# A change to a kernel

A Trainium2 kernel in raw Bass. Each change is traced through the code before it is run; then its result is given, and at the end why.

## The inputs

The reference program's inputs, by name, type and shape:

~~~text
x: float32 [8, 100, 256]
ctx_512: float32 [8, 361, 128]
L0_attn_Wk: float32 [256, 256]
L0_attn_bk: float32 [256]
L0_attn_Wv: float32 [256, 1024]
L0_attn_bv: float32 [1024]
L0_attn_Wf: float32 [1024, 256]
L0_attn_bf: float32 [256]
L0_xattn_Wq: float32 [256, 256]
L0_xattn_bq: float32 [256]
L0_xattn_Wk: float32 [128, 256]
L0_xattn_bk: float32 [256]
L0_xattn_Wv: float32 [128, 256]
L0_xattn_bv: float32 [256]
L0_ffn_W_shared: float32 [256, 256]
L0_ffn_b_shared: float32 [256]
L0_ffn_W_experts: float32 [8, 256, 256]
L0_ffn_b_experts: float32 [8, 256]
L0_ffn_W_router: float32 [8, 256]
L0_ffn_b_router: float32 [8]
L1_attn_w_qkv: float32 [768, 256]
L1_attn_w_proj: float32 [256, 256]
L1_attn_b_proj: float32 [256]
L1_xattn_Wq: float32 [256, 256]
L1_xattn_bq: float32 [256]
L1_xattn_Wk: float32 [128, 256]
L1_xattn_bk: float32 [256]
L1_xattn_Wv: float32 [128, 256]
L1_xattn_bv: float32 [256]
L1_xattn_Wo: float32 [256, 256]
L1_xattn_bo: float32 [256]
L1_ffn_centroids: float32 [8, 256]
L1_ffn_routing_bias: float32 [8]
L1_ffn_Wfc_r: float32 [8, 1024, 256]
L1_ffn_Wproj_r: float32 [8, 256, 1024]
L1_ffn_Wfc_sh: float32 [2, 1024, 256]
L1_ffn_Wproj_sh: float32 [2, 256, 1024]
L2_attn_w_qkv: float32 [256, 768]
L2_attn_b_qkv: float32 [768]
L2_attn_w_proj: float32 [256, 256]
L2_attn_b_proj: float32 [256]
L2_xattn_Wq: float32 [256, 1024]
L2_xattn_Wk: float32 [128, 1024]
L2_xattn_Wv: float32 [128, 1024]
L2_xattn_Wo: float32 [1024, 256]
L2_xattn_bo: float32 [256]
L2_ffn_w1_w: float32 [1024, 256]
L2_ffn_w1_s: float32 [1024]
L2_ffn_w2_w: float32 [1024, 256]
L2_ffn_w2_s: float32 [1024]
L2_ffn_h1_w: float32 [1024, 1024]
L2_ffn_h1_s: float32 [1024]
L2_ffn_h2_w: float32 [1024, 1024]
L2_ffn_h2_s: float32 [1024]
L2_ffn_w3_w: float32 [256, 1024]
L2_ffn_w3_s: float32 [256]
L3_attn_Wq: float32 [256, 256]
L3_attn_Wk: float32 [256, 64]
L3_attn_Wv: float32 [256, 64]
L3_attn_Wo: float32 [256, 256]
L3_xattn_Wq: float32 [256, 256]
L3_xattn_Wkv: float32 [512, 128]
L3_xattn_Wo: float32 [256, 256]
L3_ffn_gru_w_ih: float32 [3072, 256]
L3_ffn_gru_w_hh: float32 [3072, 1024]
L3_ffn_expr_w: float32 [1024, 256]
L3_ffn_ctx_w: float32 [1024, 256]
L3_ffn_ctx_b: float32 [1024]
L3_ffn_gate_w: float32 [8, 512, 256]
L3_ffn_up_w: float32 [8, 512, 256]
L3_ffn_down_w: float32 [8, 256, 512]
L3_ffn_shared_gate_w: float32 [512, 256]
L3_ffn_shared_up_w: float32 [512, 256]
L3_ffn_shared_down_w: float32 [256, 512]
~~~

## The kernel

This version passes the check below. Parts that the changes do not touch are left out, as marked.

~~~python
from contextlib import ExitStack, contextmanager
import numpy as np
import concourse.bass as bass
from concourse import mybir
F32 = mybir.dt.float32
I32 = mybir.dt.int32
ACT = mybir.ActivationFunctionType
ALU = mybir.AluOpType
AX = mybir.AxisListType.X
B, S, D, E = 8, 100, 256, 8
T = B * S
P = 128
C = D // P
NK, KR, KC = 361, 121, 3
NKP = KR * KC
CTX = 128
H = 16
HD = D // H
# ... lines 19 to 22 left out
HALF = T // 2
# ... lines 24 to 38 left out
WA, WA_N = packing(
# ... lines 40 to 45 left out
WB, WB_N = packing(
# ... lines 47 to 49 left out
WC, WC_N = packing(
# ... lines 51 to 55 left out
AT_WORK = 21500
# ... lines 57 to 65 left out
KINDS = dict(A=("first", "whole", "mixture", "turned", "cross"), B=("causal", "wide"), C=("band", "cross"))
# ... lines 67 to 72 left out
WB_USED = WB["r_bv"][0]
SMALL_LOADS = 10
PAIR_TILES = (T * 2 + E * (P - 1)) // P
TWO_HALVES = [(0, 0), (1, 0), (0, 1), (1, 1)] + [(f, half) for f in range(2, 8) for half in range(2)]
class Count:
    def __init__(self, eng, sems):
        self.eng, self.sems = eng, sems
        self.before, self.now = dict(d_evac=2, a_evac=2), {}
        self.lap, self.per, self.parity = None, {}, {"d": 0, "a": 0}
    def add(self, key, n=1):
        self.now[key] = self.now.get(key, 0) + n
        return self.now[key]
    def got(self, key):
        return self.now.get(key, 0)
    def value(self, key, n):
        value = self.before.get(key, 0) + n
# ... lines 89 to 92 left out
    def wait(self, key, n):
        self.eng.wait_ge(self.sems[key], self.value(key, n))
# ... lines 95 to 109 left out
def build(nc, dram, out):
    with ExitStack() as ctx:
        def sb(name, shape):
            return ctx.enter_context(nc.sbuf_tensor(name, shape, F32))
# ... lines 114 to 117 left out
        XNT = sb("XNT", [P, C, T])
        const = sb("const_sb", [P, CONST_N])
        arena = sb("arena", [P, ARENA])
# ... lines 121 to 124 left out
        small = sb("small", [S, 16, B, E])
        cent = sb("cent", [P, C * E])
# ... lines 127 to 130 left out
        rbias = sb("rbias", [S, E])
        banks = ctx.enter_context(nc.psum_tensor("banks", [P, 8, 512], F32))
        turned = scratch("turned", (B, D * S))
# ... lines 134 to 152 left out
        h0T = arena[:, AT_WORK:AT_WORK + 6400].rearrange("p (f t) -> p f t", f=8)
# ... lines 154 to 164 left out
        def block_of(at_, *dims):
            n_ = int(np.prod(dims))
            names_ = "abc"[:len(dims)]
            a = arena[:, at_:at_ + n_]
            return a if len(dims) == 1 else a.rearrange("p (%s) -> p %s" % (" ".join(names_), " ".join(names_)), **dict(zip(names_[:-1], dims)))
# ... lines 170 to 172 left out
        up_w = [block_of(a_, 2, 1024) for a_ in up_at[0]]
# ... lines 174 to 176 left out
        down_w = [block_of(a_, 8, D) for a_ in down_at[0]]
# ... lines 178 to 272 left out
        def room(n, start=None):
            nonlocal at
            if start is not None:
                at = start
            a = arena[:, at:at + n]
            at += n
            return a
# ... lines 280 to 289 left out
        mem = dict(A=common(WA_USED))
        here = mem["A"]
        here["ctx"] = room(B * NKP).rearrange("p (b k) -> p b k", b=B)
        here["vX"] = room(2 * KC * 512).rearrange("p (u c n) -> p u c n", u=2, c=KC)
        shared_at = at
        here["kS"] = room(4 * T).rearrange("p (c t) -> p c t", c=4)
        here["vA"] = room(2 * 1024).rearrange("p (u n) -> p u n", u=2)
# ... lines 297 to 303 stand in the diff
        gT = room(2 * S).rearrange("p (g s) -> p g s", g=2)
        f_b4 = room(D)
# ... lines 306 to 316 stand in the diff
        here["ctx"] = room(B * NKP, WB_USED).rearrange("p (b k) -> p b k", b=B)
        vbv = room(D)
        xbo_row = room(D)[0:1]
# ... lines 320 to 359 left out
        sem = {name: ctx.enter_context(nc.semaphore(name)) for name in names}
        block = ctx.enter_context(nc.Block())
        RING = {"d": 4, "a": 6}
        MARK = {}
# ... lines 364 to 370 left out
        def before(table, ph, i, own=0):
# ... lines 372 to 382 left out
        def columns_of(b, n=1):
            return slice(b * S, (b + n) * S)
# ... lines 385 to 388 left out
        def out_lag(kind):
            return 0 if kind == "mixture" else 2 if kind in ("turned", "first") else 1
        def unit_of(key):
            e, k = UNIT[key]
            return banks[:, 6 + e, :], "m_full%d" % e, "m_evac%d" % e, k
        def stored(i):
            return 16 * (i // 2 + 1)
        def drain_units(i, r):
# ... lines 397 to 402 stand in the diff
        def strip(j):
            return slice(32 * j, 32 * j + 32)
# ... lines 405 to 413 left out
        def _(pe):
            n = Count(pe, sem)
            def open_unit(ring):
                n.wait(ring + "_evac", n.got(ring + "_evac") - 1)
                bank = RING[ring] + n.parity[ring]
                n.parity[ring] ^= 1
                return banks[:, bank, :], n.add(ring + "_evac")
            def evacuated(ring, unit=None):
                n.wait(ring + "_evac", n.got(ring + "_evac") if unit is None else unit)
            def full(ring, last):
                last.then_inc(sem[ring + "_full"], 1)
                n.add(ring + "_full")
# ... lines 426 to 431 left out
            def tokens(ring, parts, cols, bias=None):
                u, k = open_unit(ring)
                for i, (a, b) in enumerate(parts):
                    last = nc.tensor.matmul(u[0:S, 0:cols], a, b, start=i == 0, stop=bias is None and i == len(parts) - 1)
                if bias is not None:
                    last = nc.tensor.matmul(u[0:S, 0:cols], ones[0:1, 0:S], bias, start=False, stop=True)
                full(ring, last)
                return k
            passed = {}
            def wait(name, value):
                if passed.get(name, 0) < value:
                    pe.wait_ge(sem[name], value)
                    passed[name] = value
            opened, ring, held = [0, 0], [1], []
            def open_m(*key):
                assert key not in UNIT, key
                e = 1 - held[0] if held else 1 - ring[0]
                ring[0] = e
                if opened[e]:
                    wait("m_evac%d" % e, opened[e])
                opened[e] += 1
                UNIT[key] = e, opened[e]
                return banks[:, 6 + e, :], "m_full%d" % e
            def need(*key):
                _, _, evac, value = unit_of(key)
                wait(evac, value)
# ... lines 458 to 471 left out
            def group_work(ph, i, r):
# ... lines 473 to 528 left out
                if (i, r) == next_at(ph):
                    turn_group(ph, len(KINDS[ph]), 0)
            def drain_unit(m):
                i, q = m // 6, m % 6
                u, full_ = open_m("C", "xw", i, q)
# ... lines 534 to 539 stand in the diff
                nc.tensor.matmul(u[:, 0:NK], w[:, c * P:(c + 1) * P], mem[ph]["ctx"][:, i % B, 0:NK], start=True, stop=True
                                 ).then_inc(sem[full_], 1)
            def values_of(ph, i, half):
                if kind_of(ph, i) == "whole":
                    w, keys = wa("x_wv").rearrange("p (h e) -> p h e", h=H), [slice(*e) for e in EXACT]
                else:
                    w = (wa("y_wv") if ph == "A" else wc("x_wv")).rearrange("p (h e) -> p h e", h=H)[:, :, 0:HD]
# ... lines 547 to 649 left out
                            last = nc.tensor.matmul(banks[0:S, 4 + jj, columns_of(c)], k_, q_, start=True, stop=True, skip_group_check=True)
                last.then_inc(sem["t_full"], 1)
# ... lines 652 to 657 stand in the diff
                for k in range(4):
                    for e in range(2):
# ... lines 660 to 663 left out
                u, full_ = open_m(ph, "sum", i, half)
# ... lines 665 to 709 left out
            def out_product(ph, i):
# ... lines 711 to 724 left out
                elif kind == "first":
                    wait("gelu", 2 * b + 2)
# ... lines 727 to 790 left out
                    nc.tensor.matmul(w[0:EXACT[c][1] - EXACT[c][0], :], mem[ph]["ctx"][:, j % B, slice(*EXACT[c])],
                                     wb("x_wv")[:, 512 * half:512 * half + 512], start=True, stop=True).then_inc(sem[full_], 1)
# ... lines 793 to 811 left out
            def stream(ph):
                for i in range(-3, items_of(ph) + 2):
                    if i == (-1 if ph == "C" else -3):
                        wait("set_done", 1 + "ABC".index(ph))
                    now, then = kind_of(ph, i), kind_of(ph, i + 1)
                    past, later = kind_of(ph, i - 1), kind_of(ph, i + 2)
                    if ph == "A" and later == "whole":
                        wait("l_wa", 32)
                        wait("l_ctxs", 16)
# ... lines 821 to 825 left out
                    for r in range(4):
# ... lines 827 to 845 left out
                        if units[:1] == [0]:
                            wait("l_gru", 16)
                            need(ph, "xT", len(KINDS[ph]), 0, 1)
                        if now == "cross":
# ... lines 850 to 855 stand in the diff
                            keys_of(ph, i + 2, r - 1)
                        if now == "cross":
# ... lines 858 to 892 left out
            def turn_rest(ph):
                wait("ln", norms_before(ph, len(KINDS[ph]), 1) + 1)
# ... lines 895 to 897 left out
            def all_features(ring, parts, half):
                u, k = open_unit(ring)
                for i, (w, x) in enumerate(parts):
                    last = nc.tensor.matmul(u[:, 0:HALF], w, x[:, half * HALF:(half + 1) * HALF],
                                            start=i == 0, stop=i == len(parts) - 1)
                full(ring, last)
                return k
# ... lines 905 to 917 stand in the diff
                return n.value("a_full", k)
            def sort_pairs(stage):
                pe.wait_ge(sem["picked"], stage + 1)
                u, _ = open_unit("d")
# ... lines 922 to 928 left out
            def turn_pairs(stage, t):
# ... lines 930 to 933 left out
                if t >= 2:
                    pe.wait_ge(sem["xt_evac"], stage * PAIR_TILES + t - 1)
# ... lines 936 to 939 left out
            def pairs_ready(stage, t):
                pe.wait_ge(sem["xt_evac"], stage * PAIR_TILES + t + 1)
# ... lines 942 to 954 left out
            def pairs_down(t, k):
                evacuated("a", k)
                pe.wait_ge(sem["l_down%d" % (t % 3)], load_of(0, t))
                u, k = open_unit("d")
                for f in range(8):
                    last = nc.tensor.matmul(u[:, 0:D], pair_h[:, t % 2, f, :], down_w[t % 3][:, f, :], start=f == 0, stop=f == 7)
                full("d", last)
# ... lines 962 to 978 stand in the diff
            RING["a"] = 2
            for t in range(PAIR_TILES + 1):
                if t + 1 < PAIR_TILES:
                    turn_pairs(0, t + 1)
                if t < PAIR_TILES:
# ... lines 984 to 987 left out
            pe.wait_ge(sem["l_up%d" % shared_slot], load_of(0, PAIR_TILES))
            features(up_w[shared_slot], range(16))
            evacuated("a")
            pe.wait_ge(sem["l_down%d" % shared_slot], load_of(0, PAIR_TILES))
            down(h0T, down_w[shared_slot], 8)
            pe.wait_ge(sem["l_wb"], 16 * 4)
            stream("B")
            pe.wait_ge(sem["l_w2"], 32)
            for q, (f, half) in enumerate(TWO_HALVES):
                if q == 2:
                    turn_rest("B")
                all_features("a", [(w1[:, kk, f * P:(f + 1) * P], XNT[:, kk, :]) for kk in range(C)], half)
                all_features("d", [(w2[:, kk, f * P:(f + 1) * P], XNT[:, kk, :]) for kk in range(C)], half)
            evacuated("d")
            MARK["slots"] = []
# ... lines 1003 to 1014 left out
            pe.wait_ge(sem["l_ctxs"], 48)
# ... lines 1016 to 1018 left out
            def token_products(i, w, units):
                rows = min(P, T - i * P)
                for q in range(units):
                    ring = "ad"[q % 2]
# ... lines 1023 to 1060 left out
            def step_of(i, turned):
                pe.wait_ge(sem["h_turned"], turned + 1)
                gates(i, 0, (0, 1, 2, 3), opens=True)
                gates(i, 1, (0, 1), opens=True)
                pe.wait_ge(sem["h_turned"], turned + 2)
# ... lines 1066 to 1131 left out
        def _(act):
# ... lines 1133 to 1139 left out
            def evac(dst, rows, cols, func=ACT.Copy, scale=1.0):
                nc.scalar.activation(dst, like(dst, take()[0:rows, 0:cols]), func, scale=scale).then_inc(sem["a_evac"], 1)
            def taken(*key):
                u, full_, evac_, value = unit_of(key)
                act.wait_ge(sem[full_], value)
                return u, evac_
            def evacuate(dst, rows, cols, *key, func=ACT.Copy, bias=0.0, scale=1.0):
                u, evac_ = taken(*key)
                nc.scalar.activation(dst, u[0:rows, 0:cols], func, bias=bias, scale=scale).then_inc(sem[evac_], 1)
            def group_work(ph, i, r):
                qA = mem[ph].get("qA")
                for s, kind in enumerate(KINDS[ph]):
                    for g in range(2):
# ... lines 1153 to 1157 left out
                        if kind == "band" and (at_, r) == (0, 3):
                            u, evac_ = taken(ph, s, g, "v")
# ... lines 1160 to 1199 left out
                if (i, r) == next_at(ph):
                    for kk in range(C):
                        u, evac_ = taken(ph, "xT", len(KINDS[ph]), 0, kk)
# ... lines 1203 to 1214 left out
            def values_of(ph, i, half):
                lo, hi, rows = ((0, 2, 120), (2, 3, KR))[half]
                u, evac_ = taken(ph, "vX", i, half)
# ... lines 1218 to 1268 left out
            def stream(ph):
                nc.scalar.preload_act_table(ACT.Exp)
                for i in range(-3, items_of(ph) + 2):
                    if i == (-1 if ph == "C" else -3):
                        act.wait_ge(sem["set_done"], 1 + "ABC".index(ph))
                    now, then = kind_of(ph, i), kind_of(ph, i + 1)
# ... lines 1275 to 1279 left out
                    for r in range(4):
# ... lines 1281 to 1292 left out
                        if now == "cross":
                            exponentials(ph, i, 2 * r + 1)
# ... lines 1295 to 1300 stand in the diff
                            nc.scalar.activation(XNT[:, :, columns_of(b)], u[:, 0:2 * S].rearrange("p (c q) -> p c q", c=C), ACT.Copy
                                                 ).then_inc(sem[evac_], 1)
                        if kind_of(ph, i - 2) == "turned" and r == 1:
                            u, evac_ = taken(ph, "oR", i - 2)
                            b = (i - 2) % B
                            nc.scalar.activation(XNT[:, :, columns_of(b)], u[:, 0:2 * S].rearrange("p (c q) -> p c q", c=C), ACT.Copy
                                                 ).then_inc(sem[evac_], 1)
# ... lines 1308 to 1310 left out
                        if past == "first" and r in (1, 2):
                            half = r - 1
                            act.wait_ge(sem["divided"], 2 * (i - 1) + half + 1)
                            for c in range(4 * half, 4 * half + 4):
# ... lines 1315 to 1321 stand in the diff
                            wide_step(ph, i, r, 1)
            evacuate(causalT[:, :], S, S, "A", "causalT")
            stream("A")
            def turned_rest():
                for b in range(4, B):
                    evac(XNT[:, :, b * S:(b + 1) * S], P, 2 * S)
# ... lines 1328 to 1339 stand in the diff
            RING["a"] = 2
            for t in range(PAIR_TILES):
                for half in range(2):
                    evac(pair_h[:, t % 2, 4 * half:4 * half + 4, :].rearrange("p f t -> p (f t)"), P, 512, ACT.Gelu)
            RING["a"] = 6
            features(range(16))
# ... lines 1346 to 1349 left out
            for q, (f, half) in enumerate(TWO_HALVES):
# ... lines 1351 to 1355 left out
                nc.scalar.activation(silu2[:, q % 2, :], u[:, 0:HALF], ACT.Silu, scale=s2[:, 0, f:f + 1]
                                     ).then_inc(sem["a_evac"], 1)
            for i in range(16):
                dst = h1T if i < 8 else h0T
                for half in range(2):
                    u = take()
                    nc.scalar.activation(dst[:, i % 8, half * HALF:(half + 1) * HALF], u[:, 0:HALF], ACT.Gelu,
                                         scale=s2[:, 2 + i // 8, i % 8:i % 8 + 1]).then_inc(sem["a_evac"], 1)
# ... lines 1364 to 1385 left out
            def gated_features(i):
# ... lines 1387 to 1389 left out
                nc.scalar.activation(silu3[:, i % 2, :], u[:, 0:HALF], ACT.Silu).then_inc(sem["a_evac"], 1)
            for i in range(8):
                gated_features(i)
            for t in range(PAIR_TILES):
# ... lines 1394 to 1397 left out
                if t == 14:
                    n.wait("gate_d", n.add("gate_d"))
                    nc.scalar.activation(small[:, 12, :, 0], small[:, 11, :, 0], ACT.Exp).then_inc(sem["gate_e"], 1)
                    n.add("gate_e")
        @block.vector
        def _(dve):
            n = Count(dve, sem)
            steps = [0]
            def step(ins):
                steps[0] += 1
                ins.then_inc(sem["v_step"], 1)
                dve.wait_ge(sem["v_step"], steps[0])
# ... lines 1410 to 1430 left out
            def emptied(last):
                last.then_inc(sem["d_evac"], 1)
            def own():
                n.wait("d_evac", n.got("d_evac"))
            def kernel_rows(u, chunks, width=S):
                return u[:, 0:chunks * width].rearrange("p (k s) -> p k s", k=chunks)
            def evac(dst, rows, cols):
                emptied(nc.vector.tensor_copy(dst, like(dst, take()[0:rows, 0:cols])))
# ... lines 1439 to 1484 left out
            def taken(*key):
                u, full_, evac_, value = unit_of(key)
                dve.wait_ge(sem[full_], value)
                return u, evac_
            def emptied_now(last, *key):
                _, _, evac_, value = unit_of(key)
# ... lines 1491 to 1503 left out
            def rotated(dst, key, scale, shift):
                rotations[0] += 1
                turn_c, turn_s = turn[:, rotations[0] % 2, 0:4 * S], turn[:, rotations[0] % 2, 4 * S:]
                for part, (name, t) in enumerate((("cos", turn_c), ("sin", turn_s))):
                    u, _ = taken(*key, part)
# ... lines 1509 to 1512 left out
            def group_work(ph, i, r):
                for s, kind in enumerate(KINDS[ph]):
                    for g in range(2):
# ... lines 1516 to 1520 left out
                        if kind == "mixture" and (at_, r) == (0, 3):
                            u, _ = taken(ph, s, g, "router")
# ... lines 1523 to 1549 left out
            def lower(ph, i):
                u, evac_ = taken(ph, "top", i)
# ... lines 1552 to 1565 left out
            def divided_half(ph, i, half):
                u, evac_ = taken(ph, "sum", i, half)
                inverse = one_over(ph, u, 0)
                signal(evac_)
                u, evac_ = taken(ph, "pv", i, half)
# ... lines 1571 to 1573 left out
            def divided(ph, i):
                kind, oT = kind_of(ph, i), mem[ph]["oT"]
                if kind == "whole":
                    u, _ = taken(ph, "pv", i)
# ... lines 1578 to 1581 left out
                elif kind != "turned":
                    u, evac_ = taken(ph, "pv", i)
                    inverse = one_over(ph, u, 16)
                    nc.vector.tensor_tensor(oT[:, 0:4 * S], u[:, 0:4 * S], inverse, ALU.mult).then_inc(sem[evac_], 1)
            def add_out(ph, i):
                u, _ = taken(ph, "out", i)
# ... lines 1588 to 1591 left out
            def drain_unit(m):
                i, q = m // 6, m % 6
                u, evac_ = taken("C", "xw", i, q)
                nc.vector.tensor_copy(xw_out[:, i % 2, 512 * q:512 * q + 512], u[:, :]).then_inc(sem[evac_], 1)
            def values_of(ph, i, half):
                whole = kind_of(ph, i) == "whole"
                u, evac_ = taken(ph, "vX", i, half)
# ... lines 1599 to 1605 left out
            def expert_pair(ph, i, j):
                b = i % B
                xs = X[:, b * D:(b + 1) * D]
                u, _ = taken(ph, "expert", i, j)
# ... lines 1610 to 1622 left out
            def own_values(ph, i):
                u, evac_ = taken(ph, "v", i, 0)
                dst = mem[ph]["vC"][0:S, i % 2, :].rearrange("p (h e) -> p h e", h=H)[:, :, 0:HD]
                nc.vector.tensor_tensor(dst, u[0:S, 0:D].rearrange("p (h e) -> p h e", h=H), vbv[0:S].rearrange("p (h e) -> p h e", h=H),
                                        ALU.add).then_inc(sem[evac_], 1)
            def first_values(ph, i, half):
                u, evac_ = taken(ph, "v", i, half)
                nc.vector.tensor_copy(mem[ph]["vA"][0:S, i % 2, 512 * half:512 * half + 512], u[0:S, 0:512]).then_inc(sem[evac_], 1)
            def wide_step(ph, i, r, e):
# ... lines 1632 to 1652 left out
                if 0 <= p + 8 < 8 * B and v_ < 6:
                    c, half = v_ // 2, v_ % 2
                    u_, evac_ = taken(ph, "vW", j, v_)
                    rows = EXACT[c][1] - EXACT[c][0]
                    nc.vector.tensor_copy(vW[0:rows, j % 2, c, 512 * half:512 * half + 512], u_[0:rows, :]).then_inc(sem[evac_], 1)
            def stream(ph):
                for i in range(-3, items_of(ph) + 2):
                    if i == (-1 if ph == "C" else -3):
                        dve.wait_ge(sem["set_done"], 1 + "ABC".index(ph))
                    now, then, past = kind_of(ph, i), kind_of(ph, i + 1), kind_of(ph, i - 1)
# ... lines 1663 to 1665 left out
                    for r in range(4):
# ... lines 1667 to 1698 left out
                        if past == "cross" and r == 1 or past in ("band", "causal", "wide") and r == 2:
                            add_out(ph, i - 1)
# ... lines 1701 to 1706 stand in the diff
                            add_out(ph, i - 2)
                            norm_after(ph, i - 2)
# ... lines 1709 to 1716 stand in the diff
                            wide_step(ph, i, r, 0)
                            wide_step(ph, i, r, 1)
            nc.vector.memset(stats[:, :, :], 0.0).then_inc(sem["d_evac"], 2)
            nc.vector.memset(small[:, :, :, :], 0.0).then_inc(sem["a_evac"], 2)
# ... lines 1721 to 1764 left out
            def pairs_chosen():
                nc.vector.tensor_tensor(chosen[:, 0:B], small[:, 8], small[:, 9], ALU.add).then_inc(sem["picked"], 1)
# ... lines 1767 to 1789 left out
            def shared_rows(then=None, batches=range(B)):
                for b in batches:
                    xs = X[:, b * D:(b + 1) * D]
                    emptied(nc.vector.tensor_tensor(xs, xs, take()[0:S, 0:D], ALU.add))
                    if then is not None:
                        own()
                        then(b)
                own()
            def pair_tiles(stage, between=lambda t: None):
                def turned(t):
                    dve.wait_ge(sem["xt_full"], stage * PAIR_TILES + t + 1)
# ... lines 1801 to 1817 left out
            def pairs_back(stage, then=lambda g: None):
                for g in range(4):
                    dve.wait_ge(sem["l_%s%d" % (("back", "fin")[stage], g)], 64 - 32 * stage)
                    for k in range(2):
                        for b in range(2 * g, 2 * g + 2):
                            xs = X[:, b * D:(b + 1) * D]
                            last = nc.vector.scalar_tensor_tensor(xs, pair_back[:, b, k, :], small[:, 5 + 2 * k, b, 0:1], xs, ALU.mult, ALU.add)
                        step(last)
                    then(g)
            phase_over()
# ... lines 1828 to 1838 stand in the diff
            pick_two(B, small[:, 0], small[:, 1])
# ... lines 1840 to 1850 stand in the diff
            phase_over()
            norm_rest("B")
            n.add("a_evac", -4)
            dve.wait_ge(sem["l_scales"], 16)
            for q, (f, half) in enumerate(TWO_HALVES):
# ... lines 1856 to 1873 left out
            n.wait("a_evac", n.got("a_evac"))
# ... lines 1875 to 2148 left out
        def _(pool):
            steps = [0]
            def step(ins):
                steps[0] += 1
                ins.then_inc(sem["g_step"], 1)
                pool.wait_ge(sem["g_step"], steps[0])
# ... lines 2155 to 2211 left out
            pool.wait_ge(sem["phase"], 1)
# ... lines 2213 to 2219 left out
            pool.wait_ge(sem["l_wb"], 16 * 4)
# ... lines 2221 to 2245 left out
            for t in range(PAIR_TILES):
                pool.wait_ge(sem["y_ready"], PAIR_TILES + t + 1)
# ... lines 2248 to 2252 left out
        def _(sp):
# ... lines 2254 to 2267 left out
            def row_of(name):
                at_, n_ = WA[name]
# ... lines 2270 to 2275 left out
            sp.dma_start(xbv, row_of("r_x_bv").rearrange("o n -> (o n)").partition_broadcast(P)).then_inc(sem["l_small"], 16)
            sp.dma_start(rtb, row_of("r_router").rearrange("o n -> (o n)").partition_broadcast(P)).then_inc(sem["l_small"], 16)
            sp.dma_start(ybv.rearrange("p (h e) -> p h e", h=H),
                         row_of("r_y_bv").rearrange("o (h e) -> (o h) e", h=H)[:, 0:HD].partition_broadcast(P)).then_inc(sem["l_small"], 16)
            sp.dma_start(abv, row_of("r_a_bv").rearrange("o (c p) -> p (o c)", p=P), allow_slow_non_contiguous=True).then_inc(sem["l_small"], 16)
            ctx_rows = dram["ctxT"].rearrange("(b p) k -> p b k", b=B)
            sp.dma_start(mem["A"]["ctx"], ctx_rows).then_inc(sem["l_ctxs"], 16)
# ... lines 2283 to 2286 left out
            sp.dma_start(cent[:, :], dram["centroids"]).then_inc(sem["l_rb"], 16)
            sp.dma_start(rbias[:, :], dram["routing_bias"].partition_broadcast(S)).then_inc(sem["l_rb"], 16)
            turned_rows = turned.rearrange("b (c p s) -> b p c s", c=C, p=P)
            turned_back = turned.rearrange("b (s d) -> b s d", s=S)
            for b in range(B):
                _, _, evac_, value = unit_of(("A", "pv", 3 * B + b))
                sp.wait_ge(sem[evac_], value)
                sp.dma_start(turned_rows[b], XNT[:, :, columns_of(b)]).then_inc(sem["o_turn"], 16)
                sp.wait_ge(sem["o_turn"], 16 * b + 16)
                if b >= 2:
                    _, full_, _, value = unit_of(("A", "oR", 3 * B + b - 2))
                    sp.wait_ge(sem[full_], value)
                sp.dma_start(XN[:, b * D:(b + 1) * D], turned_back[b]).then_inc(sem["turn%d" % (b % 2)], 16)
            fcs = dram["fc"].rearrange("(e p) n -> e p n", e=E1)
# ... lines 2301 to 2319 stand in the diff
            def load_up(stage, t):
                if t == 1 and stage == 0:
                    sp.wait_ge(sem["a_full"], MARK["shared1_up"])
                if t == shared_slot and stage == 1:
                    sp.wait_ge(sem["d_full"], MARK["shared3_up"])
                if t >= 3:
                    sp.wait_ge(sem["da"[stage == 0] + "_full"], MARK["up%d" % stage][t - 3])
                experts = (fcs, gus)[stage]
                sp.dma_start(words(up_at[stage][t % 3], 2048), experts[bass.ds(expert_of(stage, t), 1)].rearrange("o p n -> (o p) n")
                             if t < PAIR_TILES else experts[E + 1]).then_inc(sem["l_up%d" % (t % 3)], 16)
            def load_down(stage, t):
                if t == 1 and stage == 0:
                    sp.wait_ge(sem["d_full"], MARK["shared1_down"])
                if t >= 3:
                    sp.wait_ge(sem["d_full"], MARK["down%d" % stage][t - 3])
                experts, n_ = ((pjs, 2048), (dns, 1024))[stage]
                sp.dma_start(words(down_at[stage][t % 3], n_), experts[bass.ds(expert_of(stage, t), 1)].rearrange("o p n -> (o p) n")
                             if t < PAIR_TILES else experts[E + 1]).then_inc(sem["l_down%d" % (t % 3)], 16)
            def load_rows(stage, t):
                if t >= 3:
                    sp.wait_ge(sem["xt_full"], stage * PAIR_TILES + t - 2)
                sp.dma_start(pair_x[:, t % 3], pair_rows[t * P:t * P + P]).then_inc(sem["l_px%d" % (t % 3)], 16)
            def store_rows(stage, t):
                sp.wait_ge(sem["y_ready"], stage * PAIR_TILES + t + 1)
# ... lines 2344 to 2361 stand in the diff
            region_tiles = region_rows.rearrange("(t p) w -> t p w", p=P)
            def load_sorted(t):
                if t >= 5:
                    sp.wait_ge(sem["xt_full"], PAIR_TILES + t - 4)
# ... lines 2366 to 2368 left out
            def region_transfers():
# ... lines 2370 to 2388 left out
                for i in range(2):
                    sp.wait_ge(sem["l_pv%d" % i], rows_of(0, PAIR_TILES - 2 + i, 2))
                for g in range(4):
                    for k in range(2):
                        rows = pair_vals[1 + k * T:1 + (k + 1) * T].rearrange("(s b) d -> s b d", b=B)
                        sp.dma_start(pair_back[:, 2 * g:2 * g + 2, k], rows[:, 2 * g:2 * g + 2]).then_inc(sem["l_fin%d" % g], 16)
# ... lines 2395 to 2400 stand in the diff
            blank_at = WA["r_a_bv"][0]
            blank = dram["WA"][1:113, blank_at:blank_at + 8 * (D + 1)]
            sp.dma_start(region_rows.rearrange("(e q r) w -> q e (r w)", q=112, r=8), blank.unsqueeze(1).to_broadcast([112, E, 8 * (D + 1)])
                         ).then_inc(sem["l_fill"], 16)
            sp.wait_ge(sem["phase"], 3)
            load(arena[:, 6400:6432], "s2", "l_scales")
            load(arena[:, 4096:6144], "w3", "l_w3")
            sp.dma_start(w3s[0:S, :], dram["w3s"].partition_broadcast(S)).then_inc(sem["l_w3"], 16)
            def load_last_pair():
                load(arena[:, AT_WC:AT_WC + WC_N], "WC", "l_wc")
                sp.dma_start(mem["C"]["ctx"], ctx_rows).then_inc(sem["l_ctxs"], 16)
# ... lines 2412 to 2418 left out
                at_wo, _ = WC["wo"]
# ... lines 2420 to 2423 left out
            for i in range(16):
                if i >= 4:
                    sp.wait_ge(sem["a_evac"], MARK["slots"][i - 4])
# ... lines 2427 to 2442 left out
            for key in (("C", 0, 1, "q", 3, 1), ("C", 1, 1, "q", 3)):
                _, full_, _, value = unit_of(key)
                sp.wait_ge(sem[full_], value)
            load(cw.rearrange("p k g -> p (k g)"), "ctx_w", "l_cw")
            load_whh([(j, early_whh // 4, early_whh % 4) for j in range(4)])
            def store_drained(i):
                for q in (4, 5):
                    _, _, evac_, value = unit_of(("C", "xw", i, q))
                    sp.wait_ge(sem[evac_], value)
# ... lines 2452 to 2454 left out
            sp.wait_ge(sem["phase"], 4)
# ... lines 2456 to 2477 left out
                sp.wait_ge(sem["a_evac"], MARK["xw"]["a_evac"] + units)
# ... lines 2479 to 2539 left out
                sp.wait_ge(sem["phase"], 5 + g)
# ... lines 2541 to 2578 left out
def layouts(a):
# ... lines 2580 to 2597 left out
    wb = dict(
# ... lines 2599 to 2601 left out
        r_bv=pad_heads(bb[None, 2 * D:])[0], r_bo=a["L2_attn_b_proj"], r_x_bo=z("bo"))
# ... lines 2603 to 2622 left out
    return dict(
        const=pack(CONST, CONST_N, constants()), x=a["x"], ctxT=context.reshape(B * CTX, NKP),
        WA=pack(WA, WA_N, wa), WB=pack(WB, WB_N, wb), WC=pack(WC, WC_N, wc),
# ... lines 2626 to 2634 left out
def kernel(**inputs):
# ... lines 2636 to 2639 left out
    dram = {name: nc.dram_tensor(name, m.shape, F32, kind="ExternalInput").ap() for name, m in arrays.items()}
# ... lines 2641 to 2643 left out
~~~

## The check

Each version is built for the chip and then run in the instruction-level simulator with its race detector on. The run must end, and the outputs must be finite and agree with the reference within bounds. A version can fail by a data race, a semaphore race, a deadlock, NaN or inf, wrong values, a read of memory that it has not written, or a refusal by the build. The simulator fills memory that was never written with NaN and refuses most reads of bytes that still belong to an earlier tile.

## Change 1, to the kernel above

~~~diff
--- before.py
+++ after.py
@@ -297,7 +297,10 @@
         shared_end = at
         here["kX"] = room(3 * 4 * NK, shared_at).rearrange("p (u c k) -> p u c k", u=3, c=4)
         assert at <= shared_end
-        k1 = room(2 * C * NK, shared_end).rearrange("p (u c k) -> p u c k", u=2, c=C)
+        ybv = room(D, shared_end)
+        yq = room(4)
+        yk = room(4)
+        k1 = room(2 * C * NK).rearrange("p (u c k) -> p u c k", u=2, c=C)
         v1 = room(2 * KC * D).rearrange("p (u c n) -> p u c n", u=2, c=KC)
         P1 = here["pT"][0:S, 4000:4000 + 2 * NKP].rearrange("p (u k) -> p u k", u=2)
         gates4 = room(2 * P)[0:S].rearrange("p (g b e) -> p g b e", g=2, b=4)
@@ -306,11 +309,8 @@
         bf_row = room(D)[0:1]
         bo_row = room(D)[0:1]
         xbv = room(D)
-        ybv = room(D)
         rtb = room(E)
         abv = room(8)
-        yq = room(4)
-        yk = room(4)
         ak = room(4)
         assert at <= ARENA, at
         mem["B"] = here = {}
@@ -397,6 +397,9 @@
             return {(15, r): range(2 * r, 2 * r + 2), (16, 0): range(8, 11), (16, 1): range(11, 14), (16, 2): range(14, 16), (16, 3): range(16, 18)
                     }.get((i, r), ())
         DRAINED = 3
+        early_h = block_of(WB_USED, 8, HALF)
+        def early_units(i, r):
+            return {(38, 1): (0,), (38, 3): (1,), (39, 0): (2,), (39, 1): (3,), (39, 2): (4,), (39, 3): (5,), (40, 0): (6, 7)}.get((i, r), ())
         def key_chunk(c):
             return slice(120 * c, 120 * c + KR)
         EXACT = ((0, 121), (121, 241), (241, 361))
@@ -534,6 +537,14 @@
                 for kk in range(C):
                     last = nc.tensor.matmul(u[:, :], XNT[:, kk, i * P:i * P + P], wih_flat[:, kk, 512 * q:512 * q + 512], start=kk == 0, stop=kk == C - 1)
                 last.then_inc(sem[full_], 1)
+            def early_unit(m):
+                if m == 0:
+                    wait("l_shared", 16)
+                    need("A", "xT", len(KINDS["A"]), 0, 1)
+                u, full_ = open_m("A", "shared", m)
+                for kk in range(C):
+                    last = nc.tensor.matmul(u[:, 0:HALF], up_w[1][:, kk, m * P:m * P + P], XNT[:, kk, 0:HALF], start=kk == 0, stop=kk == C - 1)
+                last.then_inc(sem[full_], 1)
             def keys_of(ph, i, c):
                 w = wa("x_wk") if kind_of(ph, i) == "whole" else wa("y_wk") if ph == "A" else wc("x_wk")
                 u, full_ = open_m(ph, "kX", i, c)
@@ -652,6 +663,7 @@
             def weighted_half(ph, i, half):
                 m = mem[ph]
                 wait("t_free", before(TILES_OF, ph, i + 1))
+                need(ph, "v", i, 0)
                 need(ph, "v", i, 1)
                 by_head = m["pT"][0:S, i % 2 * H * S:(i % 2 + 1) * H * S].rearrange("p (j c q) -> p j c q", j=4, c=4)
                 u, full_ = open_m(ph, "pv", i, half)
@@ -850,6 +862,8 @@
                             key_rows(ph, i, 2 * r)
                             if units:
                                 drain_unit(units.pop(0))
+                        for m in early_units(i, r) if ph == "A" else ():
+                            early_unit(m)
                         if later == "cross":
                             keys_of(ph, i + 2, r)
                         if later == "whole" and r in (1, 2):
@@ -905,13 +919,14 @@
             def down(hid, w, chunks, of=columns_of):
                 for b in range(B):
                     tokens("d", [(hid[:, f, of(b)], w[:, f, :]) for f in range(chunks)], D)
-            def router_rows(w):
-                u, _ = open_unit("d")
-                for b in range(B):
+            def router_rows(ring, batches):
+                w = cent[:, :].rearrange("p (k e) -> p k e", k=C)
+                u, _ = open_unit(ring)
+                for n_, b in enumerate(batches):
                     for kk in range(C):
-                        last = nc.tensor.matmul(u[0:S, b * E:(b + 1) * E], XNT[:, kk, b * S:(b + 1) * S], w[:, kk, :],
+                        last = nc.tensor.matmul(u[0:S, n_ * E:(n_ + 1) * E], XNT[:, kk, columns_of(b)], w[:, kk, :],
                                                 start=kk == 0, stop=kk == C - 1)
-                full("d", last)
+                full(ring, last)
             def features(w, units):
                 for i in units:
                     k = all_features("a", [(w[:, kk, i // 2 * P:i // 2 * P + P], XNT[:, kk, :]) for kk in range(C)], i % 2)
@@ -962,17 +977,22 @@
                 MARK["down0"].append(n.value("d_full", k))
             for name in ("up0", "down0", "up1", "down1"):
                 MARK[name] = []
-            pe.wait_ge(sem["l_shared"], 16)
-            features(up_w[1], range(0, 8, 2))
+            def shared_row(b):
+                hid = early_h if b < 4 else h0T
+                tokens("d", [(hid[:, f, columns_of(b)], down_w[1][:, f, :]) for f in range(8)], D)
+            pe.wait_ge(sem["l_rb"], 32)
+            router_rows("a", range(4))
+            pe.wait_ge(sem["l_shared"], 32)
+            pe.wait_ge(sem["gelu"], 2 * B + 1)
+            shared_row(0)
             turn_rest("A")
-            pe.wait_ge(sem["l_rb"], 32)
-            router_rows(cent[:, :].rearrange("p (k e) -> p k e", k=C))
+            router_rows("d", range(4, B))
             features(up_w[1], range(1, 8, 2))
             sort_pairs(0)
-            MARK["shared1_up"] = features(up_w[1], range(8, 16))
+            MARK["shared1_up"] = features(up_w[1], range(9, 16, 2))
             evacuated("a")
-            pe.wait_ge(sem["l_shared"], 32)
-            down(h0T, down_w[1], 8)
+            for b in range(1, B):
+                shared_row(b)
             MARK["shared1_down"] = n.value("d_full", n.got("d_evac"))
             turn_pairs(0, 0)
             ups = []
@@ -1295,6 +1315,15 @@
                         for m in drain_units(i, r) if ph == "C" else ():
                             if m >= 11:
                                 drain_unit(m)
+                        if ph == "A" and (i, r) == (40, 0):
+                            for m in early_units(i, r):
+                                evacuate(early_h[:, m, :], P, HALF, "A", "shared", m, func=ACT.Gelu)
+                            for m in (4, 5):
+                                _, _, evac_, value = unit_of(("A", "shared", m))
+                                act.wait_ge(sem[evac_], value)
+                            for m in range(6):
+                                last = nc.scalar.activation(early_h[:, m, :], early_h[:, m, :], ACT.Gelu)
+                            last.then_inc(sem["gelu"], 1)
                         if past == "turned" and r == 0:
                             u, evac_ = taken(ph, "pv", i - 1)
                             b = (i - 1) % B
@@ -1315,7 +1344,7 @@
                                 o_ = mem[ph]["oT"][:, columns_of(c)]
                                 last = nc.scalar.activation(o_, o_, ACT.Gelu, bias=abv[:, c:c + 1])
                             last.then_inc(sem["gelu"], 1)
-                        if then == "turned" and r == 2:
+                        if then in ("first", "turned") and r == 2:
                             own_values(ph, i + 1, 0)
                         if ph == "B":
                             wide_step(ph, i, r, 0)
@@ -1328,12 +1357,11 @@
             def features(units):
                 for i in units:
                     evac(h0T[:, i // 2, i % 2 * HALF:i % 2 * HALF + HALF], P, HALF, ACT.Gelu)
-            features(range(0, 8, 2))
+            evac(small[:, 14, 0:4], S, 4 * E)
             turned_rest()
             act.wait_ge(sem["raw"], 1)
             nc.scalar.activation(small[:, 0:2], small[:, 14:16], ACT.Sigmoid).then_inc(sem["raw"], 1)
-            features(range(1, 8, 2))
-            features(range(8, 16))
+            features(range(1, 16, 2))
             n.wait("gate_d", n.add("gate_d"))
             nc.scalar.activation(small[:, 12, :, 0], small[:, 11, :, 0], ACT.Exp).then_inc(sem["gate_e"], 1)
             n.add("gate_e")
@@ -1701,6 +1729,9 @@
                             norm_after(ph, i - 1)
                         for m in units:
                             drain_unit(m)
+                        for m in early_units(i, r) if ph == "A" and i < 40 else ():
+                            u, evac_ = taken("A", "shared", m)
+                            nc.vector.tensor_copy(early_h[:, m, :], u[:, 0:HALF]).then_inc(sem[evac_], 1)
                         if (then == "whole" or then == "cross" and ph == "A") and r in (1, 2):
                             values_of(ph, i + 1, r - 1)
                         if kind_of(ph, i - 2) == "turned" and r == 2:
@@ -1709,8 +1740,8 @@
                         group_work(ph, i, r)
                         if then == "causal" and r == 2:
                             own_values(ph, i + 1)
-                        if then == "first" and r >= 2:
-                            first_values(ph, i + 1, r - 2)
+                        if then == "first" and r == 3:
+                            first_values(ph, i + 1, 1)
                         if r == 3 and then in ("first", "band", "cross", "causal"):
                             lower(ph, i + 1)
                         if ph == "B":
@@ -1828,11 +1859,14 @@
             norm_rest("A")
             step(nc.vector.tensor_tensor(X[:, :], X[:, :], XN[:, :], ALU.add))
             sort_tables()
+            shared_rows(batches=range(1))
             dve.wait_ge(sem["l_rb"], 32)
             u = take()
-            raw = u[0:S, 0:B * E].rearrange("p (b e) -> p b e", b=B)
-            step(nc.vector.tensor_copy(small[:, 14], raw))
-            emptied(nc.vector.tensor_tensor(small[:, 15], raw, rbias[:, :].unsqueeze(1).to_broadcast([S, B, E]), ALU.add))
+            emptied(nc.vector.tensor_copy(small[:, 14, 4:B], u[0:S, 0:4 * E].rearrange("p (b e) -> p b e", b=4)))
+            own()
+            n.add("a_evac", 1)
+            n.wait("a_evac", n.got("a_evac"))
+            step(nc.vector.tensor_tensor(small[:, 15], small[:, 14], rbias[:, :].unsqueeze(1).to_broadcast([S, B, E]), ALU.add))
             n.wait("d_evac", n.got("d_evac"))
             signal("raw")
             dve.wait_ge(sem["raw"], 2)
@@ -1840,11 +1874,11 @@
             pairs_chosen()
             pairs_placed()
             shares(B)
-            shared_rows()
+            shared_rows(batches=range(1, B))
             pair_tiles(0)
             pairs_back(0)
             shared_rows(statistics)
-            n.add("a_evac", 32 + 2 * PAIR_TILES)
+            n.add("a_evac", 24 + 2 * PAIR_TILES)
             phase_over()
             dve.wait_ge(sem["l_wb"], 16 * 4)
             stream("B")
@@ -2301,19 +2335,18 @@
             pjs = dram["pj"].rearrange("(e p) n -> e p n", e=E1)
             words = lambda at_, n_: arena[:, at_:at_ + n_]
             sp.dma_start(words(up_at[0][1], 2048), fcs[E]).then_inc(sem["l_shared"], 16)
-            sp.wait_ge(sem["phase"], 1)
+            _, _, evac_, value = unit_of(("A", "out", 4 * B - 1))
+            sp.wait_ge(sem[evac_], value)
             sp.wait_ge(sem["l_shared"], 16)
             sp.dma_start(words(down_at[0][1], 2048), pjs[E]).then_inc(sem["l_shared"], 16)
+            sp.wait_ge(sem["phase"], 1)
             sp.wait_ge(sem["zero_set"], 1)
             sp.dma_start(pair_rows.rearrange("(t p) d -> p t d", p=P), pair_y[:, 0].unsqueeze(1).to_broadcast([P, PAIR_TILES, D])
                          ).then_inc(sem["l_zero"], 16)
             sp.dma_start(arena[:, 0:WB_USED], dram["WB"][:, 0:WB_USED]).then_inc(sem["l_wb"], 16)
             bias_of = lambda name: dram["WB"][0:1, WB[name][0]:WB[name][0] + WB[name][1]]
-            sp.dma_start(vbv.rearrange("p (h e) -> p h e", h=H),
-                         bias_of("r_bv").rearrange("o (h e) -> (o h) e", h=H)[:, 0:HD].partition_broadcast(P)).then_inc(sem["l_wb"], 16)
             sp.dma_start(xbo_row, bias_of("r_x_bo")).then_inc(sem["l_wb"], 16)
-            sp.dma_start(mem["B"]["ctx"], ctx_rows).then_inc(sem["l_ctxs"], 16)
-            sp.wait_ge(sem["l_wb"], 48)
+            sp.wait_ge(sem["l_wb"], 32)
             sp.dma_start(arena[16:17, WB["wo"][0]:WB["wo"][0] + D], bias_of("r_bo")).then_inc(sem["l_wb"], 16)
             def expert_of(stage, t):
                 return sp.value_load((tiles_i, expert_il)[stage][0:1, t:t + 1], min_val=0, max_val=E - 1)
@@ -2344,18 +2377,20 @@
                 sp.dma_start(pair_outs[t * P:t * P + P], pair_y[:, t % 2]).then_inc(sem["l_py%d" % (t % 2)], 16)
             def tile_transfers(stage, last):
                 sp.wait_ge(sem["tiles_known"], stage + 1)
-                for t in range(2):
+                for t in (0, 2):
                     load_up(stage, t)
                     load_down(stage, t)
+                load_up(stage, 1)
                 sp.wait_ge(sem["l_sorted"], 16 * 16 * (stage + 1))
                 for t in range(3):
                     load_rows(stage, t)
+                load_down(stage, 1)
                 for t in range(PAIR_TILES + 2):
-                    if t + 2 <= last:
+                    if 3 <= t + 2 <= last:
                         load_up(stage, t + 2)
                     if t + 3 < PAIR_TILES:
                         load_rows(stage, t + 3)
-                    if t + 2 <= last:
+                    if 3 <= t + 2 <= last:
                         load_down(stage, t + 2)
                     if t >= 2:
                         store_rows(stage, t - 2)
@@ -2395,6 +2430,9 @@
             gus = dram["gu"].rearrange("(e p) n -> e p n", e=E3)
             dns = dram["dn"].rearrange("(e p) n -> e p n", e=E3)
             tile_transfers(0, PAIR_TILES)
+            sp.dma_start(vbv.rearrange("p (h e) -> p h e", h=H),
+                         bias_of("r_bv").rearrange("o (h e) -> (o h) e", h=H)[:, 0:HD].partition_broadcast(P)).then_inc(sem["l_wb"], 16)
+            sp.dma_start(mem["B"]["ctx"], ctx_rows).then_inc(sem["l_ctxs"], 16)
             sp.wait_ge(sem["phase"], 2)
             load(arena[:, AT_W12:AT_W12 + 2048], "w1", "l_w2")
             load(arena[:, AT_W12 + 2048:AT_W12 + 4096], "w2", "l_w2")
~~~

### Trace

1. The diff, hunk by hunk.
 - Arena: `ybv`, `yq`, `yk` move to `shared_end`; `k1` and what follows shift; the total is unchanged.
 - `early_h = block_of(WB_USED, 8, HALF)` and the schedule `early_units` are new.
 - PE `early_unit(m)`: an "m" unit in bank 6 or 7, reading `up_w[1]` and the first half of `XNT`.
 - `weighted_half` adds `need(ph, "v", i, 0)`.
 - `router_rows(ring, batches)` is split over rings "a" and "d".
 - The PE order between the phases changes: `shared_row(b)` reads `early_h` for b < 4 and `h0T` otherwise.
 - ACT: units 6 and 7, in-place Gelu of units 0 to 5, `gelu` +1, `own_values` for "first", fewer `features`.
 - DVE: copies units 0 to 5, handles only half 1 of the first values, and has new router counts.
 - SP: `down_w[1]` is loaded earlier; `vbv` and B's `ctx` are loaded after `tile_transfers(0, ...)`; the tile load order changes.

2. Arena move. 256 + 4 + 4 words leave the tail and enter before `k1`, so the sum stays equal and `assert at <= ARENA` is undisturbed. The loads name `ybv` and the other views, so they follow the move. `up_at` and `down_at` are left out, so whether these slots meet `k1` or `ybv` cannot be told.

3. Size of `early_h`. B, S = 8, 100 gives T = 800 and HALF = 400, so the block takes 8 × 400 = 3200 words, from WB_USED to WB_USED + 3200. Chunk f starts at WB_USED + 400 f.

4. What else lies there in B's plan? `here["ctx"] = room(B * NKP, WB_USED)`: NKP = 121 × 3 = 363, so 2904 words, offsets 0 to 2904. `vbv = room(D)` takes 2904 to 3160. `xbo_row = room(D)[0:1]` takes 3160 to 3416 on partition 0. The three lines stand together and `room` only adds to `at`. So `ctx` and `vbv` lie inside `early_h`, and `xbo_row` shares offsets 3160 to 3200 with it: 40 words on partition 0. These are `early_h[0, 7, 360:400]`, since 2800 + 360 = 3160.

5. Which loads were moved away? SP now issues `vbv` and `mem["B"]["ctx"]` after `tile_transfers(0, PAIR_TILES)`. There `load_down(0, 1)` waits for `d_full` at `MARK["shared1_down"]`, which is set after all of `shared_row`, so these two writes follow the reads. `sp.dma_start(xbo_row, bias_of("r_x_bo"))` stays where it was, after `wait_ge(sem["phase"], 1)`, `zero_set` and the issue of the WB load.

6. Who reads the 40 words? `shared_row(3)`, b < 4, uses `hid = early_h` and `hid[:, f, columns_of(3)]`, columns 300 to 400. With f = 7 this covers columns 360 to 399 on all 128 partitions, partition 0 included. It runs in `for b in range(1, B)`, after `turn_rest("A")`, `router_rows("d", ...)`, four odd features, `sort_pairs(0)`, four more features and `evacuated("a")`.

7. Does anything order the DMA against that read? SP's wait on phase 1 comes before the write. DVE runs `phase_over()` before `norm_rest("A")`, `shared_rows(batches=range(1))` and the router work, and `sort_pairs(0)` waits for `picked`, which DVE raises later still. PE's printed waits up to `shared_row(3)` are `l_rb`, `l_shared`, `gelu`, `picked` and ring evacuations; `l_wb` is waited on by PE only before `stream("B")`. SP waits for no `d_full` before issuing `xbo_row`. The semaphore wait is the ordering the Trainium skill's DMA page gives between a DMA and a user of its bytes, and neither direction has one here. The DMA will most likely land first, so the bias row replaces 40 activations of partition 0; either way the two accesses are unordered.

8. Would the older plan have avoided this? `down(h0T, ...)` read AT_WORK = 21500 onward, not this block. The new read of WB_USED is what brings the overlap. The finding stands on printed numbers.

9. Remaining places. `l_wb`: the WB load and `xbo_row` give 32, matching `wait_ge(..., 32)`; `r_bo` makes 48 and `vbv` 64, matching the `16 * 4` waits. Pool's wait at 64 comes after hidden lines, so its place relative to the pair stage cannot be judged.

10. `gelu`: eight "first" items with two halves give 16, plus one gives 17 = 2 * B + 1, the value PE waits for. ACT does units 6 and 7 before the in-place loop whose last instruction increments, and it has waited for the DVE evacuations of units 4 and 5; DVE is a strict FIFO and its copies of 0 to 3 are issued earlier. This count agrees.

11. `early_unit` order: units 0 to 5 at (38,1) to (39,2) plus unit 5 at (39,3) by the table, where (38,3) is unit 1. The table puts unit 4 at (39,2) and unit 5 at (39,3), so step 10's conclusion is unaffected; DVE takes i < 40, ACT takes (40,0), and all eight units have one consumer. `next_at` and the other units' order are hidden.

12. Counts of `a_evac` on DVE: router 1, odd features 8, pair tiles 2 × PAIR_TILES, later features 16. The code adds 1 and 24 + 2 × PAIR_TILES, which is the same sum; the four turned batches are counted outside, in lines left out. The router read of `small[:, 14, 0:4]` waits for `a_evac` after that add.

13. First values: ACT takes half 0 at r == 2 and DVE half 1 at r == 3; `need(ph, "v", i, 0)` closes the split across two engines. The `l_shared` DMAs are serialised by SP's wait at 16.

14. Weighing: the `xbo_row` DMA against `shared_row(3)`'s weight reads of `early_h[0, 7, 360:400]` is unordered on every schedule, and the values would also be damaged. The race detector should meet it first, as a data race between a DMA write and a TensorE read in SBUF. Hidden scheduling lines could add other trouble. The forecast is a data race.

Verdict before the run: it fails with a data race (chance of passing: 6 in 100).

### Result

The version failed with a data race.

~~~text
RaceCondition: Single-core race (core 0)
WRITE(arena) without proper synchronization with prior op WRITE(arena) which is Activation instruction #329, but this WRITE is only synchronized with Activation instructions through #328. The current op is SDMA packets on HWDGE queue of SP (qSPDynamicHW) engines 0 (#42 on engine 0).
Prior Instruction I-12132 : ACT Activation wait:S[m_full1]>=159 out=[dt.float32@arena_set+13048:[[43400, 128], [1, 400]]] in=[dt.float32@banks_set+3584:[[4096, 128], [1, 400]], 0, 1, 0] func=ActivationFunctionType.Gelu  update:S[m_evac1]++1
Current Instruction I-19799 :  SP DMACopy out=[dt.float32@arena_set+13408:[[43400, 1], [1, 256]]] in=[dt.float32@WB_set+11016:[[256, 1], [1, 256]]] queue=qSPDynamicHW mode=Copy oob_is_err=True cce_op=AluOpType.bypass single_packet=False ant_dge_precooked=True  update:S[l_wb]+=16
~~~

## Why change 1 failed

Another version passed the same check. Against the failing version:

~~~diff
--- before.py
+++ after.py
@@ -1011,6 +1011,7 @@
             pe.wait_ge(sem["l_down%d" % shared_slot], load_of(0, PAIR_TILES))
             down(h0T, down_w[shared_slot], 8)
             pe.wait_ge(sem["l_wb"], 16 * 4)
+            pe.wait_ge(sem["l_ctxs"], 32)
             stream("B")
             pe.wait_ge(sem["l_w2"], 32)
             for q, (f, half) in enumerate(TWO_HALVES):
@@ -2345,8 +2346,7 @@
                          ).then_inc(sem["l_zero"], 16)
             sp.dma_start(arena[:, 0:WB_USED], dram["WB"][:, 0:WB_USED]).then_inc(sem["l_wb"], 16)
             bias_of = lambda name: dram["WB"][0:1, WB[name][0]:WB[name][0] + WB[name][1]]
-            sp.dma_start(xbo_row, bias_of("r_x_bo")).then_inc(sem["l_wb"], 16)
-            sp.wait_ge(sem["l_wb"], 32)
+            sp.wait_ge(sem["l_wb"], 16)
             sp.dma_start(arena[16:17, WB["wo"][0]:WB["wo"][0] + D], bias_of("r_bo")).then_inc(sem["l_wb"], 16)
             def expert_of(stage, t):
                 return sp.value_load((tiles_i, expert_il)[stage][0:1, t:t + 1], min_val=0, max_val=E - 1)
@@ -2432,6 +2432,7 @@
             tile_transfers(0, PAIR_TILES)
             sp.dma_start(vbv.rearrange("p (h e) -> p h e", h=H),
                          bias_of("r_bv").rearrange("o (h e) -> (o h) e", h=H)[:, 0:HD].partition_broadcast(P)).then_inc(sem["l_wb"], 16)
+            sp.dma_start(xbo_row, bias_of("r_x_bo")).then_inc(sem["l_wb"], 16)
             sp.dma_start(mem["B"]["ctx"], ctx_rows).then_inc(sem["l_ctxs"], 16)
             sp.wait_ge(sem["phase"], 2)
             load(arena[:, AT_W12:AT_W12 + 2048], "w1", "l_w2")
~~~

The overlap is between `early_h = block_of(WB_USED, 8, HALF)` and B's `xbo_row`, which stays in its old place after `sp.wait_ge(sem["phase"], 1)` and `zero_set`. Unit 7 starts at 13048, so `early_h` starts at 13048 - 2800 = 10248. `xbo_row` starts 2904 + 256 = 3160 words in, at 13408, the DMA's printed address. Unit 7 covers 13048 to 13448, so the two share 40 words of partition 0. ACT writes unit 7 by `evacuate(early_h[:, m, :], ...)`. SP's waits cover ACT only through #328, and that write is #329.

The rule is in the message: a write to bytes of another engine's earlier write needs a semaphore path from it. The code shows no wait by SP on unit 7's `m_evac1`, nor on the reads in `shared_row(3)`.

The repair issues `xbo_row` after `tile_transfers(0, PAIR_TILES)`. There `load_down(0, 1)` waits for `MARK["shared1_down"]`, set after every `shared_row`, which itself follows `gelu`. That cures it. The other new line, `pe.wait_ge(sem["l_ctxs"], 32)`, puts PE behind B's `ctx` load and does not touch this pair. `l_wb` still reaches 64: WB 16, `r_bo` 32, `vbv` 48, `xbo_row` 64.

In the kernel before the change the same DMA was harmless to this data, because `early_h` did not exist. On a chip, bias words could replace activations before PE reads them: the code orders neither, and the DMA page makes semaphores the ordering. Not run.

The trace in hindsight. The forecast was right. Steps 4 to 7 decided it: the 40 shared words and a DMA with no wait behind it; the message's addresses confirm the first, and its "only synchronized with Activation instructions through #328" the second.

Step 7 says "PE's printed waits up to `shared_row(3)` are `l_rb`, `l_shared`, `gelu`, `picked` and ring evacuations"; `turn_rest("A")` also waits on `ln`. Step 11 says "units 0 to 5 at (38,1) to (39,2)"; the table gives 0 to 4 there, as the step then corrects. Step 14 says the detector "should meet it first, as a data race between a DMA write and a TensorE read"; the pair was the DMA write and ACT's write of unit 7.

How far SP's waits, `phase` among them, order ACT lay in left-out lines; the message settles it: through #328. The `up_at` slots (step 2) stay open.

To carry over. When a change puts an early buffer over space that the next phase's plan already owns, compare every DMA into that range, including row-sized ones, with the buffer's writes and last read, and find the semaphore wait that orders each.
